# A change to a kernel

A Trainium2 kernel in raw Bass. Each change is traced through the code before it is run; then its result is given, and at the end why.

## The inputs

The reference program's inputs, by name, type and shape:

~~~text
x: float32 [6250, 256]
src: int32 [106250]
dst: int32 [106250]
edge_type_11: int32 [106250]
L0_gnn_weight: float32 [256, 256]
L0_gnn_bias: float32 [256]
L0_gnn_alpha: float32 [11, 1]
L0_mix_Wqkv: float32 [256, 768]
L0_mix_Wout: float32 [256, 256]
L0_mix_gamma: float32 [256]
L0_ffn_sW1: float32 [256, 256]
L0_ffn_sb1: float32 [256]
L0_ffn_sW2: float32 [256, 128]
L0_ffn_sb2: float32 [128]
L0_ffn_sW3: float32 [128, 256]
L0_ffn_sb3: float32 [256]
L0_ffn_eW1: float32 [4, 256, 128]
L0_ffn_eb1: float32 [4, 128]
L0_ffn_eW2: float32 [4, 128, 64]
L0_ffn_eb2: float32 [4, 64]
L0_ffn_eW3: float32 [4, 64, 256]
L0_ffn_eb3: float32 [4, 256]
L0_ffn_gW: float32 [256, 4]
L0_ffn_gb: float32 [4]
~~~

## The kernel

This version passes the check below. Parts that the changes do not touch are left out, as marked.

~~~python
from contextlib import ExitStack
import concourse.bass as bass
from concourse import mybir
F32 = mybir.dt.float32
I32 = mybir.dt.int32
ALU = mybir.AluOpType
ACT = mybir.ActivationFunctionType
AX = mybir.AxisListType
P = 128
EPS = 1e-5
HEADS = 8
COL_SHIFT, ROW_SHIFT, ID_BITS, REL_MASK = 4, 17, 13, 15
ID_MASK = (1 << ID_BITS) - 1
BIAS = 1 << 30
PAD_ROW = 8000
class Tally:
    def __init__(self, eng, sem):
        self.eng, self.sem, self.count = eng, sem, 0
    def mark(self, ins):
        ins.then_inc(self.sem, 1)
# ... lines 21 to 26 stand in the diff
    per = tally.count - start
    with eng.Fori(first + 1, end) as i:
        if per:
            tally.count = i * per + (start - first * per)
        body(i, True)
    tally.count = start + per * (end - first)
def program(nc, x, src, dst, edge_type, gnn_w, gnn_b, alpha, wqkv, wout, gamma,
            sw1, sb1, sw2, sb2, sw3, sb3, ew1, eb1, ew2, eb2, ew3, eb3, gw, gb, out):
    N, D = x.shape
    E = src.shape[0]
    R = alpha.shape[0]
    K2 = D // P
    U = 125
    UNITS = N // U
    PAIRS = UNITS // 2
    DH = D // HEADS
    SCALE = float(DH) ** -0.5
    NE, EH1, EH2 = ew1.shape[0], ew1.shape[2], ew2.shape[2]
# ... lines 45 to 49 left out
    COLS = (1 << BITS) // P
    BLOCKS = COLS // P
    TILES = -(-MSGS // P)
    RING = 16
    HALF = RING // 2
    SUMS = 4
    LAG = 4
    BODIES = -(-TILES // RING)
    WIDE = -(-(N + P) // D) * D
    CHUNK = 10
# ... lines 60 to 62 left out
    GT0 = D + U
    with ExitStack() as ctx:
        def sb(name, shape, dt=F32):
            return ctx.enter_context(nc.sbuf_tensor(name, shape, dt))
        def sem(name):
            return ctx.enter_context(nc.semaphore(name))
# ... lines 69 to 72 left out
        base_dram = nc.dram_tensor("base_dram", (N, D), F32).ap()
        bank = [ctx.enter_context(nc.psum_tensor(f"bank{i}", [P, 512], F32)) for i in range(8)]
        wqkv_s = sb("wqkv_s", [P, K2, 3 * D])
        wout_s = sb("wout_s", [P, K2, D])
        gnnw_s = sb("gnnw_s", [P, K2, D])
        sw1_s = sb("sw1_s", [P, K2, D])
        sw2_s = sb("sw2_s", [P, K2, P])
        sw3_s = sb("sw3_s", [P, D])
        ew1_s = sb("ew1_s", [P, K2, NE, EH1])
        ew2_s = sb("ew2_s", [P, NE, EH2])
        ew3_s = sb("ew3_s", [P, NE // 2, D])
        gw_s = sb("gw_s", [P, K2, NE])
        sb1_s = sb("sb1_s", [P, K2])
        sb2_s = sb("sb2_s", [P, 1])
        eb1_s = sb("eb1_s", [P, NE])
        eb2_s = sb("eb2_s", [P, NE // 2])
        b5_s = sb("b5_s", [NE + 1, D])
        gamma_b = sb("gamma_b", [P, D])
        gnnb_b = sb("gnnb_b", [P, D])
        gb_b = sb("gb_b", [P, NE])
        alpha_b = sb("alpha_b", [P, R])
        ident = sb("ident", [P, P])
# ... lines 95 to 99 left out
        before = sb("before", [P, NE, NE])
        expert_i = sb("expert_i", [NE, 2, 2, EH2], I32)
        spread = sb("spread", [NE, NE // 2, P])
        carrier = sb("carrier", [P, 1])
        newton = sb("newton", [P, 2])
        mdif = sb("mdif", [P, 2])
        half_pow = sb("half_pow", [P, 1])
        nodes = sb("nodes", [P, WIDE])
        xin = sb("xin", [P, 2, D])
        xnt = sb("xnt", [P, 2, K2, U])
        t0 = sb("t0", [P, 2, D])
        t1 = sb("t1", [P, 2, D])
        t2 = sb("t2", [P, 2, D])
        stats = sb("stats", [P, 2, 6])
        mv = sb("mv", [P, 2, 2])
        rstd = sb("rstd", [P, 2, 1])
        n_stat = sem("n_stats")
        head = sb("head", [P, 2, 3, HEADS])
# ... lines 118 to 123 left out
        h1t = sb("h1t", [P, 2, K2, U])
        h2t = sb("h2t", [P, 2, U])
        t3t = sb("t3t", [P, 2, K2, U])
        e1t = sb("e1t", [P, 2, NE, U])
        e2t = sb("e2t", [P, 2, NE // 2, U])
        e2g = sb("e2g", [P, 2, NE // 2, U])
        g5 = sb("g5", [P, 2, NE + 1])
        g5t = sb("g5t", [NE + 1, 2, U])
        gs = sb("gs", [P, 2, 8, NE])
        gsq = sb("gsq", [P, 2, 3, NE, NE])
        sort_a = sb("sort_a", [P, COLS])
        sort_b = sb("sort_b", [P, COLS])
        agg = sb("agg", [P, K2, WIDE])
# ... lines 137 to 150 left out
        var_all = sb("var_all", [P, UNITS])
        dif_all = sb("dif_all", [P, UNITS])
        rstd_all = sb("rstd_all", [P, UNITS])
        first = sb("first", [1, COLS], I32)
        cols = sb("cols", [P, RING], I32)
        s_w = sem("weights_loaded")
        s_e = sem("edges_loaded")
        s_const = sem("constants_made")
        s_constv = sem("constants_made_dve")
        s_v = sem("dve_order")
        s_pl = sem("pool_order")
        s_xl = [sem(f"x_loaded{s}") for s in range(2)]
# ... lines 163 to 168 stand in the diff
                             "n_xn_stored", "n_xnt_stored0", "n_xnt_stored1", "n_agg_zeroed"))
        n_tstore = [n_tstore0, n_tstore1]
        b_ld = [sem(f"b_x_loaded{s}") for s in range(2)]
        b_st = [sem(f"b_xb_stored{s}") for s in range(2)]
        b_sum = sem("b_xb")
        s_order = {e: sem(f"{e}_order") for e in ("sp", "act", "pe")}
        m_neg, m_row, m_rowc = (sem(n) for n in ("neg_kmax", "neg_kmax_row", "neg_kmax_row_copied"))
        c_kv, c_exp, c_v, c_ctx, c_end = (sem(n) for n in ("c_kv", "c_kexp", "c_v", "c_context", "c_context_ended"))
        w_ctx, w_mm, w_done = (sem(n) for n in ("w_context_copied", "w_product", "mix_w_ready"))
        q_q, q_sub, q_exp, q_norm, q_tr, q_trc, q_o, q_var, q_rstd, q_ln, q_base = (sem(n) for n in (
            "q_q", "q_shifted", "q_exp", "q_softmax", "q_transposed", "q_t", "q_mix", "q_var", "q_rstd",
            "q_layernorm", "q_base"))
        s_turn, s_eva, s_key = sem("sort_blocks_turned"), sem("sort_blocks_copied"), sem("sort_turn_wanted")
        g_idx, g_mm, g_hot, g_acc = (sem(n) for n in ("columns_ready", "tile_summed", "one_hot", "accumulated"))
        g_in = [sem(f"gathered{j}") for j in range(RING)]
        f_ag, f_y, f_var, f_rstd, f_zn, f_tr, f_znt, f_h, f_relu, f_2, f_h2, f_e2, f_log, f_gl, f_ge = (
            sem(n) for n in ("f_agg", "f_y", "f_var", "f_rstd", "f_zn", "f_turned", "f_znt", "f_layer1",
                             "f_relu1", "f_layer2", "f_relu2s", "f_relu2e", "f_logits", "f_gatelogits", "f_gateexp"))
        f_p, f_pe, f_g, f_gt, f_gtc, f_gb, f_e2g, f_o, f_res = (sem(n) for n in (
# ... lines 188 to 207 left out
        def _(sp):
# ... lines 209 to 240 left out
            def rows_of(u):
                return u * U if isinstance(u, int) else sp.snap(u * U)
            t = Tally(sp, s_order["sp"])
            def p1(c, warm):
                at = c * CHUNK if not warm else sp.snap(c * CHUNK)
# ... lines 246 to 252 left out
                sp.dma_start(xn_dram.rearrange("(u p) d -> p u d", p=U)[:, bass.ds(at, CHUNK), :],
                             x_all[0:U, bass.ds(at, CHUNK), :]).then_inc(n_store, 16)
            repeat(sp, t, p1, 0, CHUNKS)
            def xb(b, warm):
                at = [rows_of(2 * b + s) for s in range(2)]
                for s in range(2):
                    if warm:
                        sp.wait_ge(b_sum, 2 * b + s - 1)
                    sp.dma_start(xin[0:U, s], x[bass.ds(at[s], U), :]).then_inc(b_ld[s], 16)
                for s in range(2):
                    sp.wait_ge(b_sum, 2 * b + s + 1)
                    sp.dma_start(xb_dram[bass.ds(at[s], U), :], t2[0:U, s]).then_inc(b_st[s], 16)
            repeat(sp, t, xb, 0, PAIRS)
            for s in range(2):
                sp.wait_ge(n_tstore[s], 16 * CHUNKS)
                sp.wait_ge(b_st[s], 16 * PAIRS)
            def load_xnt(b, freed, count, warm):
                at = 2 * b if not warm else sp.snap(2 * b)
                if count is not None:
                    sp.wait_ge(freed, count)
                sp.dma_start(xnt[:].rearrange("p s k n -> p s (k n)"),
                             xnt_dram[:, bass.ds(at, 2), :]).then_inc(s_tl, 16)
# ... lines 275 to 277 left out
            def p3(b, warm):
                at = [rows_of(2 * b + s) for s in range(2)]
                if warm:
                    load_xnt(b, q_q, 2 * b, warm)
                else:
                    load_xnt(b, c_kv, UNITS, warm)
                for s in range(2):
                    if warm:
                        sp.wait_ge(q_base, 2 * b)
                    sp.dma_start(xin[0:U, s], xb_dram[bass.ds(at[s], U), :]).then_inc(s_xl[s], 16)
                for s in range(2):
                    sp.wait_ge(q_base, 2 * b + s + 1)
                    sp.dma_start(base_dram[bass.ds(at[s], U), :], t2[0:U, s]).then_inc(s_stored[s], 16)
# ... lines 291 to 308 stand in the diff
            t.mark(pool.memset(ident[:], 0.0))
            t.mark(pool.memset(ones[:], 1.0))
            t.mark(pool.memset(half_pow[:], -0.5))
            pool.memset(zeros[:], 0.0).then_inc(s_const, 1)
            t.mark(pool.memset(g5[:], 1.0))
            t.mark(pool.memset(before[:], 1.0))
            t.settle()
            pool.affine_select(out=ident[:], in_=ident[:], compare_op=ALU.not_equal, fill=1.0, base=0,
                               pattern=[[-1, P]], channel_multiplier=1).then_inc(s_const, 1)
            pool.affine_select(out=before[:], in_=before[:], compare_op=ALU.is_gt, fill=0.0, base=0,
                               pattern=[[1, NE], [-1, NE]], channel_multiplier=0).then_inc(s_const, 1)
            pool.iota(iota_p[:], [[0, 1]], base=0, channel_multiplier=1).then_inc(s_const, 1)
            pool.iota(expert_i[:], [[2, 2], [1, 2], [0, EH2]], base=0, channel_multiplier=-1).then_inc(s_const, 1)
# ... lines 322 to 328 left out
            def xb(b, warm):
                for s in range(2):
# ... lines 331 to 333 left out
                    pool.tensor_tensor(t2[0:U, s], xin[0:U, s], gnnb_b[0:U], ALU.add).then_inc(b_sum, 1)
            repeat(pool, t, xb, 0, PAIRS)
            pool.wait_ge(n_store, 16 * CHUNKS)
            pool.wait_ge(n_cp, UNITS)
            pool.memset(agg[:], 0.0).then_inc(n_zero, 1)
            for s in range(2):
                pool.wait_ge(n_tstore[s], 16 * CHUNKS)
            pool.wait_ge(n_kt, UNITS)
            def gathers(i, warm):
                for j in range(RING):
                    if j % HALF == 0:
                        t.settle()
                        pool.wait_ge(g_idx, 2 * i + j // HALF + 1)
# ... lines 347 to 351 left out
        def _(act):
# ... lines 353 to 375 left out
            act.copy(nkrow[:], bank[2][0:1, 0:D].rearrange("p (k n) -> p k n", k=K2)).then_inc(m_rowc, 1)
            for n, (to, signs) in enumerate(turns):
                for q in range(2):
                    act.wait_ge(s_turn, 4 * n + q + 1)
                    for lo, hi, sc in signs[q]:
                        last = act.activation((sort_a, sort_b)[to][:, lo:hi], bank[q][:, lo - 512 * q:hi - 512 * q],
                                              ACT.Copy, scale=sc)
                    last.then_inc(s_eva, 1)
            def p2(b, warm):
                for s in range(2):
# ... lines 386 to 389 left out
                    act.activation(t0[0:U, s], bank[4 + s][0:U, 0:D], ACT.Exp).then_inc(c_exp, 1)
                    act.copy(t1[0:U, s], bank[4 + s][0:U, D:2 * D]).then_inc(c_v, 1)
            repeat(act, t, p2, 0, PAIRS)
            def p3(b, warm):
                for s in range(2):
                    u = 2 * b + s
                    act.wait_ge(q_sub, u + 1)
                    if warm:
                        act.wait_ge(q_tr, u - 1)
                    for h in range(HEADS):
                        last = act.activation(t0[0:U, s, h * DH:(h + 1) * DH], bank[4 + s][0:U, h * DH:(h + 1) * DH],
                                              ACT.Exp, bias=head[0:U, s, 2, h:h + 1])
                    last.then_inc(q_exp, 1)
                for s in range(2):
                    u = 2 * b + s
                    act.wait_ge(q_tr, u + 1)
                    if warm:
# ... lines 407 to 445 stand in the diff
            def do(ins):
                t.mark(ins)
                t.settle()
            V = nc.vector
            dve.wait_ge(s_const, 7)
            dve.wait_ge(s_w, 16 * (NW + 1))
            for b in range(7):
                t.mark(V.tensor_scalar(bit_i[:, b:b + 1], iota_p[:], b, 1, ALU.logical_shift_right, ALU.bitwise_and))
            t.mark(V.memset(kmax[:], -3.0e38))
            t.mark(V.tensor_scalar(spread[:].rearrange("e q p -> e (q p)"),
                                   expert_i[:].rearrange("e q h g -> e (q h g)"), 0.0, None, ALU.is_equal))
            t.settle()
# ... lines 458 to 476 left out
            at = 0
            nready = 0
            def compare(j, k, negated=False, ready=False):
# ... lines 480 to 497 left out
                for n, (y, x0, x1, op) in enumerate(todo):
                    if negated:
                        ins = V.scalar_tensor_tensor(y, x1, -1.0, x0, ALU.mult, op)
# ... lines 501 to 590 left out
            def accumulate(tile, j, r0):
# ... lines 592 to 594 left out
                V.tensor_tensor(window, bank[j % SUMS][:, 0:K2 * P].rearrange("p (k n) -> p k n", k=K2), window,
                                ALU.add).then_inc(g_acc, 1)
            def firsts(tile, count):
                _, vals = nc.values_load_multi_w_load_instructions(
                    first[0:1, bass.ds(tile, count)], engines=[dve.engine], min_val=0, max_val=N - 1,
                    skip_runtime_bounds_check_because="clamped to the last node when unpacked, and rows are not negative")
                return vals
            def gather_body(i, started, beside):
                before_rows = firsts(RING * i - LAG, LAG) if started else None
                for q in range(RING // LAG):
                    rows = firsts(RING * i + q * LAG, LAG)
                    for m in range(LAG):
                        j = q * LAG + m
                        tile = RING * i + j
                        V.tensor_scalar(hot[:, j], nodes[:, bass.ds(rows[m], P)], row_f[:, bass.ds(tile, 1)],
                                        wgt[:, bass.ds(tile, 1)], ALU.is_equal, ALU.mult).then_inc(g_hot, 1)
                        if before_rows:
                            accumulate(tile - LAG, (j - LAG) % RING, before_rows[m])
                        if j in beside:
                            beside[j]()
                    if q == 0 and started:
                        unpack_cols(RING * i + HALF, HALF)
                    if q == 2:
                        unpack_cols(RING * i + RING, 0)
                    before_rows = rows
            repeat(dve, t, lambda i, warm: gather_body(i, warm, {}), 0, PAIRS)
            dve.wait_ge(c_end, K2)
            for h in range(HEADS):
                k, p0 = h // 4, DH * (h % 4)
                t.mark(V.tensor_copy(ctx_t[p0:p0 + DH, k, p0:p0 + DH], bank[6 + k][p0:p0 + DH, h * DH:(h + 1) * DH]))
            for k in range(K2):
                t.mark(V.reciprocal(ksum_r[:, k:k + 1], bank[6 + k][:, D:D + 1]))
            t.settle()
            V.tensor_scalar(ksum_r[:], ksum_r[:], SCALE, None, ALU.mult).then_inc(w_ctx, 1)
            dve.wait_ge(w_ctx, 1)
            dve.wait_ge(w_mm, 1)
# ... lines 631 to 649 stand in the diff
                t.mark(V.tensor_scalar(mean, mean, 0.5, None, ALU.mult))
# ... lines 651 to 673 stand in the diff
                dve.wait_ge(q_ln, 2 * b + 2)
                for s in range(2):
                    dve.wait_ge(s_xl[s], 16 * b + 16)
                    dve.wait_ge(s_stored[s], 16 * b)
                    V.scalar_tensor_tensor(t2[0:U, s], t1[0:U, s], rstd[0:U, s], xin[0:U, s], ALU.mult,
                                           ALU.add).then_inc(q_base, 1)
            def p3_steps(b, warm):
                def heads_max():
                    for s in range(2):
                        q = bank[4 + s][0:U, 0:D].rearrange("p (h d) -> p h d", h=HEADS)
                        dve.wait_ge(q_q, 2 * b + s + 1)
                        t.mark(V.tensor_reduce(head[0:U, s, 0], q, AX.X, ALU.max))
                    t.settle()
                    for s in range(2):
                        V.tensor_scalar(head[0:U, s, 2], head[0:U, s, 0], -1.0, None, ALU.mult).then_inc(q_sub, 1)
                def heads_scale():
                    for s in range(2):
                        e = t0[0:U, s].rearrange("p (h d) -> p h d", h=HEADS)
                        dve.wait_ge(q_exp, 2 * b + s + 1)
                        do(V.tensor_reduce(head[0:U, s, 0], e, AX.X, ALU.add))
                        do(V.reciprocal(head[0:U, s, 1], head[0:U, s, 0]))
                        V.tensor_tensor(e, e, head[0:U, s, 1].unsqueeze(2).to_broadcast([U, HEADS, DH]),
                                        ALU.mult).then_inc(q_norm, 1)
                steps = {6: heads_max, 11: heads_scale}
                if warm:
                    steps[3] = lambda: mix_norm(b - 1)
                return steps
# ... lines 701 to 761 stand in the diff
            pe.wait_ge(s_const, 7)
            pe.wait_ge(s_w, 16 * (NW + 1))
            def turn_unit(src_ap, s, to, o, done):
                for k in range(K2):
                    last = pe.transpose(to[:, o + k * U:o + k * U + U], src_ap[:, k * P:(k + 1) * P], ident[0:U, 0:U])
                last.then_inc(done, 1)
            t = Tally(pe, s_order["pe"])
            def p1(c, warm):
                for m in range(CHUNK + 1):
                    u = c * CHUNK + m
# ... lines 772 to 776 left out
                    if m >= 1:
# ... lines 778 to 780 left out
                        for f in range(K2):
                            for k in range(K2):
                                last = M(bank[3 + (m - 1) % 5][:, f * U:f * U + U],
                                         wqkv_s[:, k, D + f * P:D + f * P + P], xnt_ring[:, m - 1, k],
                                         start=(k == 0), stop=(k == K2 - 1))
                        last.then_inc(n_kt, 1)
            repeat(pe, t, p1, 0, CHUNKS)
            pe.wait_ge(m_neg, 1)
            for k in range(K2):
                last = pe.transpose(bank[2][0:1, k * P:(k + 1) * P], nkmax[:, k:k + 1], ident[:])
            last.then_inc(m_row, 1)
            pe.wait_ge(m_rowc, 1)
            for n, (to, _) in enumerate(turns):
                pe.wait_ge(s_key, n + 1)
                for q in range(4):
                    for c in range(4 * q, 4 * q + 4):
                        last = pe.transpose(bank[q][:, (c - 4 * q) * P:(c - 4 * q + 1) * P],
                                            (sort_a, sort_b)[1 - to][:, c * P:(c + 1) * P], ident[:])
                    last.then_inc(s_turn, 1)
            def sums(i, started, beside):
                for j in range(RING):
                    tile = RING * i + j
                    if j in beside:
                        beside[j]()
                    pe.wait_ge(g_in[j], 16 * i + 16)
                    pe.wait_ge(g_hot, tile + 1)
                    if started or j >= SUMS:
                        pe.wait_ge(g_acc, tile - SUMS + 1)
                    elif j == 0:
                        pe.wait_ge(s_eva, 2 * len(turns))
                    for k in range(K2):
                        last = M(bank[j % SUMS][:, k * P:(k + 1) * P], gath[:, j, k * P:(k + 1) * P], hot[:, j],
                                 start=True, stop=True)
                    last.then_inc(g_mm, 1)
            def p2_steps(b, warm):
# ... lines 816 to 828 left out
                def context():
                    for s in range(2):
# ... lines 831 to 833 left out
                        for k in range(K2):
                            M(bank[6 + k][:, 0:D], t1[0:U, s, k * P:(k + 1) * P], t0[0:U, s],
                              start=not warm and s == 0, stop=False, skip_group_check=True)
                            last = M(bank[6 + k][:, D:D + 1], t0[0:U, s, k * P:(k + 1) * P], ones[0:U, 0:1],
                                     start=False, stop=False, skip_group_check=True)
                        last.then_inc(c_ctx, 1)
# ... lines 840 to 847 left out
            for k in range(K2):
                last = M(bank[4][:, k * D:k * D + D], ctx_t[:, k], wout_s[:, k], start=True, stop=True)
            last.then_inc(w_mm, 1)
            pe.wait_ge(w_done, K2)
            def p3_steps(b, warm):
                def query():
                    pe.wait_ge(s_tl, 16 * (PAIRS + 1) + 16 * b)
                    for s in range(2):
                        if warm:
                            pe.wait_ge(q_trc, 2 * b + s - 1)
                        for k in range(K2):
                            last = M(bank[4 + s][0:U, 0:D], xnt[:, s, k], wqkv_s[:, k, 0:D], start=(k == 0),
                                     stop=(k == K2 - 1))
                        last.then_inc(q_q, 1)
                def turn_query():
                    for s in range(2):
                        pe.wait_ge(q_norm, 2 * b + s + 1)
                        turn_unit(t0[0:U, s], s, bank[4 + s], 0, q_tr)
                def mix():
                    for s in range(2):
                        pe.wait_ge(q_trc, 2 * b + s + 1)
                        if warm:
                            pe.wait_ge(q_ln, 2 * b)
                        for k in range(K2):
                            last = M(bank[6 + s][0:U, 0:D], h1t[:, s, k], mix_w[:, k], start=(k == 0),
                                     stop=(k == K2 - 1))
# ... lines 874 to 935 stand in the diff
        "L0_ffn_gW", "L0_ffn_gb"]
def kernel(**inputs):
    import numpy as _np
    import concourse.bacc as _bacc
    from concourse import mybir as _mybir
    from concourse.bass_utils import run_bass_kernel_spmd as _run
    nc = _bacc.Bacc("TRN2", target_bir_lowering=False, num_devices=1)
    arrays, args = {}, []
    for name in _INS:
        a = _np.ascontiguousarray(inputs[name])
        arrays[f"in_{name}_dram"] = a
        args.append(nc.dram_tensor(f"in_{name}_dram", a.shape, _mybir.dt.from_np(a.dtype), kind="ExternalInput").ap())
    shape = inputs["x"].shape
# ... lines 949 to 952 left out
~~~

## The check

Each version is built for the chip and then run in the instruction-level simulator with its race detector on. The run must end, and the outputs must be finite and agree with the reference within bounds. A version can fail by a data race, a semaphore race, a deadlock, NaN or inf, wrong values, a read of memory that it has not written, or a refusal by the build. The simulator fills memory that was never written with NaN and refuses most reads of bytes that still belong to an earlier tile.

## Change 1, to the kernel above

~~~diff
--- before.py
+++ after.py
@@ -21,6 +21,22 @@
         self.count = self.count + 1
     def settle(self):
         self.eng.wait_ge(self.sem, self.count)
+class FinalUnits:
+    def __init__(self, nc, eng, first_rows, ring, unit_rows, units):
+        self.nc, self.eng, self.first_rows, self.ring = nc, eng, first_rows, ring
+        self.unit_rows, self.units = unit_rows, units
+        self.begun = eng.alloc_register(f"units_begun_{eng.engine.name}")
+        eng.reg_mov(self.begun, 0)
+    def next(self):
+        return self.eng.snap(self.begun, min_val=0, max_val=self.units - 1)
+    def begin(self):
+        self.eng.reg_add(self.begun, self.begun, 1)
+    def due(self, i, n):
+        _, rows = self.nc.values_load_multi_w_load_instructions(
+            self.first_rows[0:1, bass.ds(i * self.ring, 1)], engines=[self.eng.engine], min_val=0,
+            max_val=self.unit_rows * self.units - 1,
+            skip_runtime_bounds_check_because="clamped to the last node when unpacked, and rows are not negative")
+        return self.eng.If(n * self.unit_rows + (self.unit_rows - 1) < rows[0])
 def repeat(eng, tally, body, first, end):
     start = tally.count
     body(first, False)
@@ -163,6 +179,7 @@
         s_tl = sem("xt_pair_loaded")
         s_stored = [sem(f"stored{s}") for s in range(2)]
         s_tstored = [sem(f"t_stored{s}") for s in range(2)]
+        f_order = sem("final_order")
         s_x = [sem(f"x_loaded_chunk{c}") for c in range(CHUNKS)]
         n_var, n_rstd, n_xn, n_cp, n_tr, n_trc, n_kt, n_kmax, n_store, n_tstore0, n_tstore1, n_zero = (
             sem(n) for n in ("n_var", "n_rstd", "n_xn", "n_copied", "n_transposed", "n_xnt", "n_kt", "n_kmax",
@@ -291,18 +308,22 @@
             repeat(sp, t, p3, 0, PAIRS)
             for s in range(2):
                 sp.wait_ge(s_stored[s], 16 * PAIRS)
-            def p5(b, warm):
-                at = [rows_of(2 * b + s) for s in range(2)]
-                for s in range(2):
-                    if warm:
-                        sp.wait_ge(f_res, 2 * b + s - 1)
-                    sp.dma_start(xin[0:U, s], base_dram[bass.ds(at[s], U), :]).then_inc(s_xl[s], 16)
-                for s in range(2):
-                    sp.wait_ge(f_res, 2 * b + s + 1)
-                    sp.dma_start(out[bass.ds(at[s], U), :], t2[0:U, s]).then_inc(s_stored[s], 16)
-            repeat(sp, t, p5, 0, PAIRS)
-            for s in range(2):
-                sp.wait_ge(s_stored[s], 32 * PAIRS)
+            sp.wait_ge(g_idx, 2)
+            final = FinalUnits(nc, sp, first, RING, U, UNITS)
+            def load_base(n):
+                at = sp.snap(n * U)
+                sp.wait_ge(q_base, n + UNITS)
+                sp.dma_start(xin[0:U, 0], base_dram[bass.ds(at, U), :]).then_inc(s_xl[0], 16)
+                final.begin()
+            with sp.Fori(2 * PAIRS, BODIES) as i:
+                n = final.next()
+                with final.due(i, n):
+                    load_base(n)
+            with sp.Fori(0, UNITS) as i:
+                n = final.next()
+                with sp.If(n < UNITS):
+                    load_base(n)
+            sp.wait_ge(s_stored[0], 16 * PAIRS + 16 * UNITS)
         @block.gpsimd
         def _(pool):
             t = Tally(pool, s_pl)
@@ -407,39 +428,48 @@
                         act.wait_ge(q_o, u - 1)
                     act.copy(h1t[:, s], bank[4 + s][:, 0:K2 * U].rearrange("p (k n) -> p k n", k=K2)).then_inc(q_trc, 1)
             repeat(act, t, p3, 0, PAIRS)
-            def p5(b, warm):
-                for s in range(2):
-                    u = 2 * b + s
-                    if warm:
-                        act.wait_ge(f_y, u - 1)
-                    else:
-                        act.wait_ge(g_acc, RING * BODIES)
-                    act.copy(xnt[:, s], agg[:, :, bass.ds(u * U, U)]).then_inc(f_ag, 1)
-                    act.wait_ge(f_tr, u + 1)
-                    if warm:
-                        act.wait_ge(f_h, u - 1)
-                    act.copy(t3t[:, s], bank[s][:, D:D + K2 * U].rearrange("p (k n) -> p k n", k=K2)).then_inc(f_znt, 1)
-                    act.wait_ge(f_gl, u + 1)
-                    act.activation(gs[0:U, s, 1], gs[0:U, s, 0], ACT.Exp).then_inc(f_ge, 1)
-                    act.wait_ge(f_h, u + 1)
-                    if warm:
-                        act.wait_ge(f_2, u - 1)
-                    for k in range(K2):
-                        act.activation(h1t[:, s, k], bank[2 + s][:, k * U:k * U + U], ACT.Relu,
-                                       bias=sb1_s[:, k:k + 1])
-                    for e in range(NE):
-                        last = act.activation(e1t[:, s, e], bank[4 + s][:, e * U:e * U + U], ACT.Relu,
-                                              bias=eb1_s[:, e:e + 1])
-                    last.then_inc(f_relu, 1)
-                    act.wait_ge(f_p, u + 1)
-                    act.activation(gs[0:U, s, 4], gs[0:U, s, 3], ACT.Exp).then_inc(f_pe, 1)
-                    act.wait_ge(f_2, u + 1)
-                    if warm:
-                        act.wait_ge(f_o, u - 1)
-                    act.activation(h2t[:, s], bank[2 + s][:, D:D + U], ACT.Relu, bias=sb2_s[:, 0:1]).then_inc(f_h2, 1)
-                    act.wait_ge(f_gt, u + 1)
-                    act.copy(g5t[:, s], bank[2 + s][0:NE + 1, GT0:GT0 + U]).then_inc(f_gtc, 1)
-            repeat(act, t, p5, 0, PAIRS)
+            final = FinalUnits(nc, act, first, RING, U, UNITS)
+            def weights_out(n):
+                act.wait_ge(f_gt, n)
+                act.copy(g5t[:, 0], bank[5][0:NE + 1, GT0:GT0 + U]).then_inc(f_gtc, 1)
+            def result_out(n):
+                at = n * U - U if isinstance(n, int) else act.snap(nc.s_assert_within(n * U - U, 0, N - U))
+                act.wait_ge(f_res, n)
+                act.dma_start(out[bass.ds(at, U), :], t2[0:U, 0]).then_inc(s_stored[0], 16)
+            def unit(i, n):
+                with act.If(n > 0):
+                    weights_out(n)
+                act.wait_ge(g_acc, i * RING)
+                act.copy(xnt[:, 0], agg[:, :, bass.ds(n * U, U)]).then_inc(f_ag, 1)
+                with act.If(n > 0):
+                    result_out(n)
+                act.wait_ge(f_tr, n + 1)
+                act.copy(t3t[:, 0], bank[4][:, D:D + K2 * U].rearrange("p (k n) -> p k n", k=K2)).then_inc(f_znt, 1)
+                act.wait_ge(f_h, n + 1)
+                for k in range(K2):
+                    act.activation(h1t[:, 0, k], bank[5][:, k * U:k * U + U], ACT.Relu, bias=sb1_s[:, k:k + 1])
+                for e in range(NE):
+                    last = act.activation(e1t[:, 0, e], bank[6][:, e * U:e * U + U], ACT.Relu, bias=eb1_s[:, e:e + 1])
+                last.then_inc(f_relu, 1)
+                act.wait_ge(f_gl, n + 1)
+                act.activation(gs[0:U, 0, 1], gs[0:U, 0, 0], ACT.Exp).then_inc(f_ge, 1)
+                act.wait_ge(f_p, n + 1)
+                act.activation(gs[0:U, 0, 4], gs[0:U, 0, 3], ACT.Exp).then_inc(f_pe, 1)
+                act.wait_ge(f_2, n + 1)
+                act.activation(h2t[:, 0], bank[5][:, D:D + U], ACT.Relu, bias=sb2_s[:, 0:1]).then_inc(f_h2, 1)
+                final.begin()
+            for s in range(2):
+                act.wait_ge(s_stored[s], 16 * PAIRS)
+            with act.Fori(2 * PAIRS, BODIES) as i:
+                n = final.next()
+                with final.due(i, n):
+                    unit(i, n)
+            with act.Fori(0, UNITS) as i:
+                n = final.next()
+                with act.If(n < UNITS):
+                    unit(BODIES, n)
+            weights_out(UNITS)
+            result_out(UNITS)
         @block.vector
         def _(dve):
             t = Tally(dve, s_v)
@@ -631,19 +661,16 @@
             for k in range(K2):
                 V.tensor_scalar(mix_w[:, k], bank[4][:, k * D:k * D + D], ksum_r[:, k:k + 1], None,
                                 ALU.mult).then_inc(w_done, 1)
-            def inverse_root(y, v):
-                a = newton[0:U, 0:v.shape[-1]]
-                do(V.tensor_scalar(y.bitcast(I32), v.bitcast(I32), 1, None, ALU.logical_shift_right))
-                do(V.tensor_scalar(y.bitcast(I32), y.bitcast(I32), -1.0, float(0x5F3759DF), ALU.mult, ALU.add))
-                for _ in range(3):
-                    do(V.tensor_tensor(a, y, y, ALU.mult))
-                    do(V.scalar_tensor_tensor(a, a, -0.5, v, ALU.mult, ALU.mult))
-                    do(V.scalar_tensor_tensor(y, a, 1.5, y, ALU.add, ALU.mult))
-            def moments(src0, src1):
-                t.mark(V.bn_stats(stats[0:U, 0], src0))
-                do(V.bn_stats(stats[0:U, 1], src1))
-                st = stats[0:U]
-                mean, var, dif = mv[0:U, :, 0], mv[0:U, :, 1], mdif[0:U]
+            def moments(t, units):
+                def do(ins):
+                    t.mark(ins)
+                    t.settle()
+                for q, unit in enumerate(units):
+                    t.mark(V.bn_stats(stats[0:U, q], unit))
+                t.settle()
+                w = len(units)
+                st = stats[0:U, 0:w]
+                mean, var, dif = mv[0:U, 0:w, 0], mv[0:U, 0:w, 1], mdif[0:U, 0:w]
                 t.mark(V.tensor_tensor(mean, st[:, :, 1], st[:, :, 4], ALU.add))
                 t.mark(V.tensor_tensor(dif, st[:, :, 1], st[:, :, 4], ALU.subtract))
                 do(V.tensor_tensor(var, st[:, :, 2], st[:, :, 5], ALU.add))
@@ -651,23 +678,17 @@
                 do(V.scalar_tensor_tensor(dif, dif, 0.25, dif, ALU.mult, ALU.mult))
                 do(V.scalar_tensor_tensor(var, var, 1.0 / D, dif, ALU.mult, ALU.add))
                 do(V.tensor_scalar(var, var, EPS, None, ALU.add))
-                inverse_root(rstd[0:U, :, 0], var)
-            def moments1(src0):
-                do(V.bn_stats(stats[0:U, 0], src0))
-                st = stats[0:U, 0]
-                mean, var, dif = mv[0:U, 0, 0:1], mv[0:U, 0, 1:2], mdif[0:U, 0:1]
-                t.mark(V.tensor_tensor(mean, st[:, 1:2], st[:, 4:5], ALU.add))
-                t.mark(V.tensor_tensor(dif, st[:, 1:2], st[:, 4:5], ALU.subtract))
-                do(V.tensor_tensor(var, st[:, 2:3], st[:, 5:6], ALU.add))
-                t.mark(V.tensor_scalar(mean, mean, 0.5, None, ALU.mult))
-                do(V.scalar_tensor_tensor(dif, dif, 0.25, dif, ALU.mult, ALU.mult))
-                do(V.scalar_tensor_tensor(var, var, 1.0 / D, dif, ALU.mult, ALU.add))
-                do(V.tensor_scalar(var, var, EPS, None, ALU.add))
-                inverse_root(rstd[0:U, 0], var)
+                y, a = rstd[0:U, 0:w, 0], newton[0:U, 0:w]
+                do(V.tensor_scalar(y.bitcast(I32), var.bitcast(I32), 1, None, ALU.logical_shift_right))
+                do(V.tensor_scalar(y.bitcast(I32), y.bitcast(I32), -1.0, float(0x5F3759DF), ALU.mult, ALU.add))
+                for _ in range(3):
+                    do(V.tensor_tensor(a, y, y, ALU.mult))
+                    do(V.scalar_tensor_tensor(a, a, -0.5, var, ALU.mult, ALU.mult))
+                    do(V.scalar_tensor_tensor(y, a, 1.5, y, ALU.add, ALU.mult))
             def mix_norm(b):
                 for s in range(2):
                     dve.wait_ge(q_o, 2 * b + s + 1)
-                moments(bank[6][0:U, 0:D], bank[7][0:U, 0:D])
+                moments(t, [bank[6][0:U, 0:D], bank[7][0:U, 0:D]])
                 for s in range(2):
                     V.scalar_tensor_tensor(t1[0:U, s], bank[6 + s][0:U, 0:D], mv[0:U, s, 0:1], gamma_b[0:U],
                                            ALU.subtract, ALU.mult).then_inc(q_ln, 1)
@@ -701,61 +722,89 @@
             gather_body(PAIRS, True, p3_steps(0, False))
             repeat(dve, t, lambda i, warm: gather_body(i, True, p3_steps(i - PAIRS, True)), PAIRS + 1, 2 * PAIRS)
             mix_norm(PAIRS - 1)
-            repeat(dve, t, lambda i, warm: gather_body(i, True, {}), 2 * PAIRS, BODIES)
+            final = FinalUnits(nc, dve, first, RING, U, UNITS)
+            f = Tally(dve, f_order)
+            HEAD_STEPS = 35
+            def experts(n):
+                dve.wait_ge(f_2, n)
+                for q in range(NE // 2):
+                    last = V.tensor_scalar(e2t[:, 0, q], bank[7][:, q * U:q * U + U], eb2_s[:, q:q + 1], 0.0,
+                                           ALU.add, ALU.max)
+                last.then_inc(f_e2, 1)
+                dve.wait_ge(f_e2, n)
+                dve.wait_ge(f_gb, n)
+                V.tensor_tensor(e2g[:, 0], e2t[:, 0], bank[6][:, 0:2 * U].rearrange("p (q n) -> p q n", q=2),
+                                ALU.mult).then_inc(f_e2g, 1)
+            def result(n):
+                dve.wait_ge(f_o, n)
+                dve.wait_ge(s_stored[0], n * 16 + (16 * PAIRS - 16))
+                V.tensor_tensor(t2[0:U, 0], bank[7][0:U, 0:D], t1[0:U, 0], ALU.add).then_inc(f_res, 1)
+            def residual(n):
+                f.count = n * HEAD_STEPS
+                dve.wait_ge(f_y, n + 1)
+                dve.wait_ge(s_xl[0], n * 16 + (16 * PAIRS + 16))
+                V.tensor_tensor(t1[0:U, 0], bank[4][0:U, 0:D], xin[0:U, 0], ALU.add).then_inc(q_base, 1)
+                dve.wait_ge(q_base, n + (UNITS + 1))
+                moments(f, [t1[0:U, 0]])
+                V.tensor_scalar(t0[0:U, 0], t1[0:U, 0], mv[0:U, 0, 0:1], rstd[0:U, 0], ALU.subtract,
+                                ALU.mult).then_inc(f_zn, 1)
+            def gates(n):
+                def do(ins):
+                    f.mark(ins)
+                    f.settle()
+                g = gs[0:U, 0]
+                h = head[0:U, 0, 0]
+                dve.wait_ge(f_log, n + 1)
+                do(V.tensor_tensor(g[:, 0], bank[4][0:U, 0:NE], gb_b[0:U], ALU.add))
+                do(V.tensor_reduce(h[:, 0:1], g[:, 0], AX.X, ALU.max))
+                V.tensor_scalar(g[:, 0], g[:, 0], h[:, 0:1], None, ALU.subtract).then_inc(f_gl, 1)
+                dve.wait_ge(f_ge, n + 1)
+                do(V.tensor_reduce(h[:, 0:1], g[:, 1], AX.X, ALU.add))
+                do(V.reciprocal(h[:, 1:2], h[:, 0:1]))
+                V.tensor_scalar(g[:, 3], g[:, 1], h[:, 1:2], None, ALU.mult).then_inc(f_p, 1)
+                dve.wait_ge(f_p, n + 1)
+                mine = g[:, 3].unsqueeze(2).to_broadcast([U, NE, NE])
+                other = g[:, 3].unsqueeze(1).to_broadcast([U, NE, NE])
+                sq = gsq[0:U, 0]
+                f.mark(V.tensor_tensor(sq[:, 0], other, mine, ALU.is_gt))
+                do(V.tensor_tensor(sq[:, 1], other, mine, ALU.is_equal))
+                do(V.tensor_tensor(sq[:, 1], sq[:, 1], before[0:U], ALU.mult))
+                do(V.tensor_tensor(sq[:, 2], sq[:, 1], sq[:, 0], ALU.add))
+                do(V.tensor_reduce(g[:, 5], sq[:, 2], AX.X, ALU.add))
+                dve.wait_ge(f_pe, n + 1)
+                do(V.scalar_tensor_tensor(g[:, 6], g[:, 5], 1.5, g[:, 4], ALU.is_lt, ALU.mult))
+                do(V.tensor_reduce(h[:, 2:3], g[:, 6], AX.X, ALU.add))
+                do(V.reciprocal(h[:, 3:4], h[:, 2:3]))
+                V.tensor_scalar(g5[0:U, 0, 0:NE], g[:, 6], h[:, 3:4], None, ALU.mult).then_inc(f_g, 1)
+            def after_first(n, step):
+                def run():
+                    with dve.If(n > 0):
+                        step(n)
+                return run
+            def unit_steps(n):
+                def both():
+                    after_first(n, result)()
+                    residual(n)
+                return {3: after_first(n, experts), 9: both, 14: lambda: gates(n)}
+            with dve.Fori(2 * PAIRS, BODIES) as i:
+                n = final.next()
+                with final.due(i, n):
+                    gather_body(i, True, unit_steps(n))
+                    final.begin()
+                with dve.Else():
+                    gather_body(i, True, {})
             rows = firsts(RING * BODIES - LAG, LAG)
             for m in range(LAG):
                 accumulate(RING * BODIES - LAG + m, RING - LAG + m, rows[m])
-            def p5(b, warm):
-                for s in range(2):
-                    u = 2 * b + s
-                    dve.wait_ge(f_y, u + 1)
-                    dve.wait_ge(s_xl[s], 16 * (PAIRS + 1) + 16 * b)
-                    do(V.tensor_tensor(t1[0:U, s], bank[s][0:U, 0:D], xin[0:U, s], ALU.add))
-                    moments1(t1[0:U, s])
-                    if warm:
-                        dve.wait_ge(f_tr, u - 1)
-                    V.tensor_scalar(t0[0:U, s], t1[0:U, s], mv[0:U, 0, 0:1], rstd[0:U, 0], ALU.subtract,
-                                    ALU.mult).then_inc(f_zn, 1)
-                    g = gs[0:U, s]
-                    h = head[0:U, s, 0]
-                    dve.wait_ge(f_log, u + 1)
-                    do(V.tensor_tensor(g[:, 0], bank[s][0:U, 0:NE], gb_b[0:U], ALU.add))
-                    do(V.tensor_reduce(h[:, 0:1], g[:, 0], AX.X, ALU.max))
-                    V.tensor_scalar(g[:, 0], g[:, 0], h[:, 0:1], None, ALU.subtract).then_inc(f_gl, 1)
-                    dve.wait_ge(f_ge, u + 1)
-                    do(V.tensor_reduce(h[:, 0:1], g[:, 1], AX.X, ALU.add))
-                    do(V.reciprocal(h[:, 1:2], h[:, 0:1]))
-                    V.tensor_scalar(g[:, 3], g[:, 1], h[:, 1:2], None, ALU.mult).then_inc(f_p, 1)
-                    dve.wait_ge(f_p, u + 1)
-                    mine = g[:, 3].unsqueeze(2).to_broadcast([U, NE, NE])
-                    other = g[:, 3].unsqueeze(1).to_broadcast([U, NE, NE])
-                    sq = gsq[0:U, s]
-                    t.mark(V.tensor_tensor(sq[:, 0], other, mine, ALU.is_gt))
-                    do(V.tensor_tensor(sq[:, 1], other, mine, ALU.is_equal))
-                    do(V.tensor_tensor(sq[:, 1], sq[:, 1], before[0:U], ALU.mult))
-                    do(V.tensor_tensor(sq[:, 2], sq[:, 1], sq[:, 0], ALU.add))
-                    do(V.tensor_reduce(g[:, 5], sq[:, 2], AX.X, ALU.add))
-                    dve.wait_ge(f_pe, u + 1)
-                    do(V.scalar_tensor_tensor(g[:, 6], g[:, 5], 1.5, g[:, 4], ALU.is_lt, ALU.mult))
-                    do(V.tensor_reduce(h[:, 2:3], g[:, 6], AX.X, ALU.add))
-                    do(V.reciprocal(h[:, 3:4], h[:, 2:3]))
-                    if warm:
-                        dve.wait_ge(f_gt, u - 1)
-                    V.tensor_scalar(g5[0:U, s, 0:NE], g[:, 6], h[:, 3:4], None, ALU.mult).then_inc(f_g, 1)
-                    dve.wait_ge(f_2, u + 1)
-                    for q in range(NE // 2):
-                        last = V.tensor_scalar(e2t[:, s, q], bank[6][:, q * U:q * U + U], eb2_s[:, q:q + 1], 0.0,
-                                               ALU.add, ALU.max)
-                    last.then_inc(f_e2, 1)
-                    dve.wait_ge(f_gb, u + 1)
-                    if warm:
-                        dve.wait_ge(f_o, u - 1)
-                    V.tensor_tensor(e2g[:, s], e2t[:, s], bank[6][:, D:D + 2 * U].rearrange("p (q n) -> p q n", q=2),
-                                    ALU.mult).then_inc(f_e2g, 1)
-                    dve.wait_ge(f_o, u + 1)
-                    dve.wait_ge(s_stored[s], 16 * PAIRS + 16 * b)
-                    V.tensor_tensor(t2[0:U, s], bank[7][0:U, 0:D], t1[0:U, s], ALU.add).then_inc(f_res, 1)
-            repeat(dve, t, p5, 0, PAIRS)
+            with dve.Fori(0, UNITS) as i:
+                n = final.next()
+                with dve.If(n < UNITS):
+                    steps = unit_steps(n)
+                    for j in sorted(steps):
+                        steps[j]()
+                    final.begin()
+            experts(UNITS)
+            result(UNITS)
         @block.tensor
         def _(pe):
             M = nc.tensor.matmul
@@ -874,62 +923,82 @@
                         last.then_inc(q_o, 1)
                 return {1: query, 12: turn_query, 15: mix}
             repeat(pe, t, lambda i, warm: sums(i, True, p3_steps(i - PAIRS, warm)), PAIRS, 2 * PAIRS)
-            repeat(pe, t, lambda i, warm: sums(i, True, {}), 2 * PAIRS, BODIES)
-            def p5(b, warm):
-                for s in range(2):
-                    u = 2 * b + s
-                    pe.wait_ge(f_ag, u + 1)
-                    if warm:
-                        pe.wait_ge(f_gl, u - 1)
-                    else:
-                        pe.wait_ge(g_acc, RING * BODIES)
+            final = FinalUnits(nc, pe, first, RING, U, UNITS)
+            def turn_weights(n):
+                pe.wait_ge(f_g, n)
+                pe.wait_ge(f_h2, n)
+                pe.transpose(bank[5][0:NE + 1, GT0:GT0 + U], g5[0:U, 0], ident[0:U, 0:U]).then_inc(f_gt, 1)
+            def spread_weights(n):
+                pe.wait_ge(f_gtc, n)
+                for q in range(NE // 2):
+                    last = M(bank[6][:, q * U:q * U + U], spread[:, q], g5t[0:NE, 0], start=True, stop=True)
+                last.then_inc(f_gb, 1)
+            def mlp_out(n):
+                pe.wait_ge(f_e2g, n)
+                M(bank[7][0:U, 0:D], h2t[:, 0], sw3_s[:], start=True, stop=False)
+                M(bank[7][0:U, 0:D], g5t[:, 0], b5_s[:], start=False, stop=False)
+                for q in range(NE // 2):
+                    last = M(bank[7][0:U, 0:D], e2g[:, 0, q], ew3_s[:, q], start=False, stop=(q == 1))
+                last.then_inc(f_o, 1)
+            def graph_out(n):
+                pe.wait_ge(f_ag, n + 1)
+                for k in range(K2):
+                    last = M(bank[4][0:U, 0:D], xnt[:, 0, k], gnnw_s[:, k], start=(k == 0), stop=(k == K2 - 1))
+                last.then_inc(f_y, 1)
+            def turn_z(n):
+                pe.wait_ge(f_zn, n + 1)
+                turn_unit(t0[0:U, 0], 0, bank[4], D, f_tr)
+            def first_layers(n):
+                pe.wait_ge(f_znt, n + 1)
+                for k in range(K2):
+                    last = M(bank[4][0:U, 0:NE], t3t[:, 0, k], gw_s[:, k], start=(k == 0), stop=(k == K2 - 1))
+                last.then_inc(f_log, 1)
+                for p in range(K2):
                     for k in range(K2):
-                        last = M(bank[s][0:U, 0:D], xnt[:, s, k], gnnw_s[:, k], start=(k == 0), stop=(k == K2 - 1))
-                    last.then_inc(f_y, 1)
-                    pe.wait_ge(f_zn, u + 1)
-                    turn_unit(t0[0:U, s], s, bank[s], D, f_tr)
-                    pe.wait_ge(f_znt, u + 1)
-                    if warm:
-                        pe.wait_ge(f_gtc, u - 1)
-                        pe.wait_ge(f_relu, u - 1)
+                        M(bank[5][:, p * U:p * U + U], sw1_s[:, k, p * P:p * P + P], t3t[:, 0, k],
+                          start=(k == 0), stop=(k == K2 - 1))
+                for e in range(NE):
                     for k in range(K2):
-                        last = M(bank[s][0:U, 0:NE], t3t[:, s, k], gw_s[:, k], start=(k == 0),
+                        last = M(bank[6][:, e * U:e * U + U], ew1_s[:, k, e], t3t[:, 0, k], start=(k == 0),
                                  stop=(k == K2 - 1))
-                    last.then_inc(f_log, 1)
-                    for f in range(K2):
-                        for k in range(K2):
-                            M(bank[2 + s][:, f * U:f * U + U], sw1_s[:, k, f * P:f * P + P], t3t[:, s, k],
-                              start=(k == 0), stop=(k == K2 - 1))
-                    for e in range(NE):
-                        for k in range(K2):
-                            last = M(bank[4 + s][:, e * U:e * U + U], ew1_s[:, k, e], t3t[:, s, k], start=(k == 0),
-                                     stop=(k == K2 - 1))
-                    last.then_inc(f_h, 1)
-                    pe.wait_ge(f_relu, u + 1)
-                    for k in range(K2):
-                        M(bank[2 + s][:, D:D + U], sw2_s[:, k], h1t[:, s, k], start=(k == 0), stop=(k == K2 - 1))
-                    pe.wait_ge(f_e2g, u)
-                    for e in range(NE):
-                        p0 = EH2 * (e % 2)
-                        last = M(bank[6][p0:p0 + EH2, (e // 2) * U:(e // 2) * U + U], ew2_s[:, e], e1t[:, s, e],
-                                 start=True, stop=True)
-                    last.then_inc(f_2, 1)
-                    pe.wait_ge(f_g, u + 1)
-                    pe.wait_ge(f_h2, u + 1)
-                    pe.transpose(bank[2 + s][0:NE + 1, GT0:GT0 + U], g5[0:U, s], ident[0:U, 0:U]).then_inc(f_gt, 1)
-                    pe.wait_ge(f_gtc, u + 1)
-                    pe.wait_ge(f_e2, u + 1)
-                    for q in range(NE // 2):
-                        last = M(bank[6][:, D + q * U:D + q * U + U], spread[:, q], g5t[0:NE, s], start=True, stop=True)
-                    last.then_inc(f_gb, 1)
-                    pe.wait_ge(f_res, u)
-                    M(bank[7][0:U, 0:D], h2t[:, s], sw3_s[:], start=True, stop=False)
-                    M(bank[7][0:U, 0:D], g5t[:, s], b5_s[:], start=False, stop=False)
-                    pe.wait_ge(f_e2g, u + 1)
-                    for q in range(NE // 2):
-                        last = M(bank[7][0:U, 0:D], e2g[:, s, q], ew3_s[:, q], start=False, stop=(q == 1))
-                    last.then_inc(f_o, 1)
-            repeat(pe, t, p5, 0, PAIRS)
+                last.then_inc(f_h, 1)
+            def second_layers(n):
+                pe.wait_ge(f_relu, n + 1)
+                for k in range(K2):
+                    M(bank[5][:, D:D + U], sw2_s[:, k], h1t[:, 0, k], start=(k == 0), stop=(k == K2 - 1))
+                for e in range(NE):
+                    p0 = EH2 * (e % 2)
+                    last = M(bank[7][p0:p0 + EH2, (e // 2) * U:(e // 2) * U + U], ew2_s[:, e], e1t[:, 0, e],
+                             start=True, stop=True)
+                last.then_inc(f_2, 1)
+            def after_first(n, step):
+                def run():
+                    with pe.If(n > 0):
+                        step(n)
+                return run
+            def unit_steps(n):
+                def both():
+                    after_first(n, mlp_out)()
+                    graph_out(n)
+                return {0: after_first(n, turn_weights), 1: after_first(n, spread_weights), 5: both,
+                        11: lambda: turn_z(n), 12: lambda: first_layers(n), 15: lambda: second_layers(n)}
+            with pe.Fori(2 * PAIRS, BODIES) as i:
+                n = final.next()
+                with final.due(i, n):
+                    sums(i, True, unit_steps(n))
+                    final.begin()
+                with pe.Else():
+                    sums(i, True, {})
+            with pe.Fori(0, UNITS) as i:
+                n = final.next()
+                with pe.If(n < UNITS):
+                    steps = unit_steps(n)
+                    for j in sorted(steps):
+                        steps[j]()
+                    final.begin()
+            turn_weights(UNITS)
+            spread_weights(UNITS)
+            mlp_out(UNITS)
 _INS = ["x", "src", "dst", "edge_type_11", "L0_gnn_weight", "L0_gnn_bias", "L0_gnn_alpha", "L0_mix_Wqkv",
         "L0_mix_Wout", "L0_mix_gamma", "L0_ffn_sW1", "L0_ffn_sb1", "L0_ffn_sW2", "L0_ffn_sb2", "L0_ffn_sW3",
         "L0_ffn_sb3", "L0_ffn_eW1", "L0_ffn_eb1", "L0_ffn_eW2", "L0_ffn_eb2", "L0_ffn_eW3", "L0_ffn_eb3",
~~~

### Trace

1. Inventory of the diff.
- `FinalUnits`: a per-engine register `units_begun`, `next`, `begin`, and `due`, which compares `n*U+124` with `first[16i]`.
- Semaphores: adds `f_order`.
- SP: p5 becomes `load_base(n)`, using `xin[:,0]`, `s_xl[0]` and `q_base`; the final wait is on `s_stored[0]`.
- Activation: `weights_out`, `result_out` and `unit`, on slot 0 and banks 4, 5, 6, with the output DMA issued here.
- Vector: `moments(t, units)` replaces three helpers. `experts`, `result`, `residual` and `gates` run beside `gather_body`, with a new tally `f` and `HEAD_STEPS = 35`.
- Tensor: seven helpers on banks 4 to 7 beside `sums`, then a tail loop.

2. Sizes. `PAD_ROW = 8000` suggests N = 8000, so UNITS = 64 and PAIRS = 32. With D = 256, `GT0` is 381 and `GT0 + U` is 506, inside a 512-word bank.

3. Is a unit complete when it is declared due? `due` needs `n*125+124 < first[16i]`, and Activation waits `g_acc` for `i * RING` before copying `agg` columns `n*U..n*U+124`. If tile starts ascend, later windows begin above those columns, so concurrent accumulates do not touch the bytes. With first rows clamped to 7999, unit 63 needs 7999 < 7999, so it falls to the tail loop. At least the last unit is always left there.

4. SP counts. After p3, `q_base` is 64 and `s_xl[0]` is 512. Load 0 waits `q_base >= 64` and brings `s_xl[0]` to 528. `residual(0)` waits `0*16 + 512 + 16 = 528` and raises `q_base` to 65. Load 1 waits 65. These agree.

5. Store counts. `result(1)` waits `16 + 512 - 16 = 512`, then `result_out(1)` stores and gives 528, and `result(2)` waits 528. SP finally waits 512 + 1024, which matches 64 stores. Activation waits for 512 on both slots before its first output DMA, so two issuers do not mix on `s_stored[0]`.

6. Banks. Bank 4: `graph_out(n)` overwrites what `gates(n-1)` read, and `turn_weights(n)` waited `f_g >= n`. Bank 5: `turn_weights` waits `f_h2`, and `first_layers(n)` follows `spread_weights`' `f_gtc`. Bank 6: `spread_weights` waits `f_gtc`, which Activation issues after its relu reads; `first_layers` follows `mlp_out`'s `f_e2g`. Bank 7: `second_layers(n)` waits `f_relu >= n+1`, and Activation had waited `f_res >= n` in `result_out` before that. The `sums` banks are 0 to 3, disjoint from these.

7. Does the interleaving with the gather close a cycle? In a due body i the Vector engine at j=3 has accumulated tile 16i-1, so `g_acc` is 16i and Activation can issue `f_ag`. `experts(n)` waits `f_gb`, posted at Tensor step 1. Tensor sum 0 needs `g_acc >= 16i-3`, posted by Vector at j=0. Tensor step 5 needs `f_e2g` (Vector j=3) and `f_ag`. Vector j=9 needs `f_o` and `f_y` from Tensor step 5. Tensor 11 and 12 need `f_zn` (j=9) and `f_znt`. Vector j=14 needs `f_log` from step 12, then `f_ge` after `f_relu`, then `f_pe`. No cycle arises from this ordering alone.

8. Does the tally `f` match its semaphore? `residual(n)` sets `f.count = n * HEAD_STEPS`, that is 35n, and every later `settle` waits `f_order` for that base plus the marks so far. The semaphore must therefore rise by exactly 35 per unit. `f_order` is raised only through `f.mark`.

9. Marks in `moments(f, [t1[0:U, 0]])`, with one unit: `bn_stats` 1; mean 2; dif 3; var 4; mean by 0.5 (the unchanged line between the hunks) 5; dif squared 6; var with dif 7; EPS 8. Root: shift 9, magic constant 10, then three rounds of three, giving 19. The closing `tensor_scalar` goes to `f_zn`, not `f_order`.

10. Marks in `gates`: gate bias add 20; max reduce 21; the subtraction goes to `f_gl`. Sum reduce 22; reciprocal 23; the product goes to `f_p`. `is_gt` 24; `is_equal` 25; times `before` 26; add 27; reduce to `g[:, 5]` 28; `scalar_tensor_tensor` 29; reduce 30; reciprocal 31. The last product goes to `f_g`.

11. The constant says 35 and the code yields 31. Could anything else add four? `experts` increments `f_e2` and `f_e2g`, `result` increments `f_res`, and `residual` itself increments `q_base` and `f_zn`. `gather_body` itself marks no tally, and `f` is created after it. `mix_norm` passes `t`, not `f`. Had two `bn_stats` been passed the total would be 32, still not 35. Nothing supplies the rest.

12. First trips by hand. Unit 0: base 0, waits from 1 to 31, all met; `f_order` ends at 31. Unit 1: `f.count` becomes 35; `bn_stats` is marked, so the count is 36 and the semaphore 32. `t.settle()` in `moments` is `dve.wait_ge(f_order, 36)`. The only engine that raises `f_order` is the Vector engine, which is now blocked at that wait. A later unit would be worse: unit 2 would wait 71 against 63.

13. Consequence: `f_zn` stays at 1. Tensor stops in `turn_z(1)` at `f_zn >= 2`, Activation at `f_tr >= 2`, and SP after load 1, or in load 2 once it waits `q_base >= 67` against 66. Nothing is left to move. This happens on every schedule once unit 1 starts, whether in the gather loop or in the tail loop.

14. Remaining places. `next` states `max_val = units - 1`, while the tail loop reads the register at 64 once all units are begun. How the builder or simulator treats that bound is not shown, and at run time it would come after unit 1. `unpack_cols` lies in left-out lines, so whether it marks `t` inside the new Fori cannot be told. In `both`, `result` reads `t1` just before `residual` writes it on the same queue; the Trainium skill's "VectorE: DVE Perf Modes" page warns of same-engine read-after-write, and this is a write after a read, for which it states no failure. It cannot outrank the hang.

15. Weighing. The handshakes, banks and DMA counts balance, but the per-unit stride of `f_order` is 35 where 31 increments occur. The forecast is a hang at the first `settle` of unit 1, certain on every order. The `max_val` bound is the only candidate for an earlier build refusal and is unsupported by the printed lines.

Verdict before the run: it deadlocks (chance of passing: 4 in 100).

### Result

The version failed with a data race.

~~~text
RaceCondition: Single-core race (core 0)
WRITE(t1) without proper synchronization with prior op READ(t1) which is DVE instruction #3428, but this WRITE is only synchronized with DVE instructions through #3425.
Prior Instruction I-4233 : DVE TensorTensor wait:S[stored0]>=R[DVE_tmp_4230] out=[dt.float32@t2_set:[[512, 125], [1, 256]]] in=[dt.float32@bank7_set:[[512, 125], [1, 256]], dt.float32@t1_set:[[512, 125], [1, 256]]] op=AluOpType.add  update:S[f_result]++1
Current Instruction I-4244 : DVE TensorTensor wait:S[x_loaded0]>=R[DVE_tmp_4241] out=[dt.float32@t1_set:[[512, 125], [1, 256]]] in=[dt.float32@bank4_set:[[512, 125], [1, 256]], dt.float32@xin_set:[[512, 125], [1, 256]]] op=AluOpType.add  update:S[q_base]++1
~~~

## Trying a fix

The current instruction I-4244 writes t1 in `residual(n)`. The prior I-4233, DVE instruction #3428, reads t1 in `result(n)`. Step 14 names the pair but dismisses it. The waits before the write, on `f_y` and `s_xl[0]`, cover no completion of `result(n)`; the message puts the write's cover at #3425. The change set this off by calling `result(n)` immediately before `residual(n)` on one `t1[0:U, 0]`. `residual` must wait `f_res >= n` before writing, which is trivially met at n = 0 and needs no new semaphore. The race stops the run before the hang of steps 8 to 13: `moments` marks 19 and `gates` 12, so `f_order` rises by 31 per unit, and `HEAD_STEPS` must be 31.

~~~diff
--- before.py
+++ after.py
@@ -725,5 +725,5 @@
             final = FinalUnits(nc, dve, first, RING, U, UNITS)
             f = Tally(dve, f_order)
-            HEAD_STEPS = 35
+            HEAD_STEPS = 31
             def experts(n):
                 dve.wait_ge(f_2, n)
@@ -742,4 +742,5 @@
             def residual(n):
                 f.count = n * HEAD_STEPS
+                dve.wait_ge(f_res, n)
                 dve.wait_ge(f_y, n + 1)
                 dve.wait_ge(s_xl[0], n * 16 + (16 * PAIRS + 16))
~~~

`result(n)` raises `f_res` to n on the same queue, so the new wait orders the read before the write and closes no cycle. With 31, unit 1 first settles at 32, the value reached. Slots, banks and other counts balance on a recount. The main risks are `next`, whose stated maximum is 63 while the tail loop reads 64, and left-out `unpack_cols`, which may mark the older tally in the new loop. Chance of passing: 66 in 100.

The patched version read memory that it had not written, or went out of bounds.

~~~text
OOBError: RegAP byte_offset=6400000 out of bounds for memref base_dram with byte size max_offset=6400000
~~~

### A second try, on top of the first

The first fault is gone and one it hid shows: neither race nor hang stopped the run. At 6400000 bytes, `base_dram` with D = 256 holds N = 6250 rows, so UNITS = 50. The offset 6400000 is row 6250, the start of unit 50, which `load_base` reaches after waiting `q_base >= 100`, the total of 50 plus 50 residuals. So the tail's `sp.If(n < UNITS)` let n = 50 through. `next` declares at most `units - 1`, which makes that comparison look always true, so the builder likely dropped the guard. The register does reach 50. The bound must be `units`; the same call feeds all four tail guards. SP's address then needs its narrower range stated inside the guard, as `result_out` already does.

~~~diff
--- before.py
+++ after.py
@@ -29,5 +29,5 @@
         eng.reg_mov(self.begun, 0)
     def next(self):
-        return self.eng.snap(self.begun, min_val=0, max_val=self.units - 1)
+        return self.eng.snap(self.begun, min_val=0, max_val=self.units)
     def begin(self):
         self.eng.reg_add(self.begun, self.begun, 1)
@@ -312,5 +312,5 @@
             final = FinalUnits(nc, sp, first, RING, U, UNITS)
             def load_base(n):
-                at = sp.snap(n * U)
+                at = sp.snap(nc.s_assert_within(n * U, 0, N - U))
                 sp.wait_ge(q_base, n + UNITS)
                 sp.dma_start(xin[0:U, 0], base_dram[bass.ds(at, U), :]).then_inc(s_xl[0], 16)
~~~

With a maximum of 50, `n < UNITS` must be decided at run time, so a trip at n = 50 does nothing on any engine. The only other address, `agg` at `n * U`, ends at 6375, inside WIDE = 6400, and `result_out` asserts its own range. The risks are an assertion that the build treats differently on SP, or a late fault in the last unit's draining that no run has yet reached. Chance of passing: 80 in 100.

The patched version passed the check.

The run confirms the order on `f_res`, the count 31 and the bound 50 together; the patched version was not run on a chip. It cures the race. It gives up the chance that `residual(n)` starts its add before `result(n)` completes. The "stated maximum is 63" and "reads 64" of the first forecast are false: these are 49 and 50. The dropped guard stays an inference, since bound and assertion changed together.

## Why change 1 failed

The rule for the first fault comes from its message: for the race detector, program order on the Vector engine does not order one compute instruction's write after an earlier one's read. `graph_out(n)` needs `f_ag`, which Activation posts before `result_out(n)` waits `f_res`, and `load_base` waits only `q_base`. So neither route reaches the read's completion.

The old p5 was covered. SP waited `f_res >= 2 * b + s - 1` before loading `xin[0:U, s]`, and Vector waited that load in `s_xl[s]` before writing `t1[0:U, s]`, last read two units earlier.

The second fault's rule: a range declared for a register must hold every value it takes, or a guard built on it cannot be relied on. The old p5 had a fixed number of trips and needed no guard.

For the chip, the Trainium skill's "VectorE: DVE Perf Modes" page reports stale reads on trn2 for a same-engine read-after-write with no semaphore. This fault is a write-after-read, and whether it does harm on a chip is not settled here.

The trace in hindsight. Step 14 went wrong. It found the exact pair, "`result` reads `t1` just before `residual` writes it on the same queue", then dropped it because it took the skill page's warning to concern a read after a write. Listing what `residual` waits for and tracing each wait back to `f_res` would have shown no edge, as would listing the removed SP wait on `f_res`.

The count in steps 9 to 12 holds: 31 marks against 35. The hang itself was not run, but with 31 the second run got far enough for SP to pass `q_base >= 100`. Step 15 ranked it wrongly: in unit 1, `result(1)` and the `t1` write both come before the first `f.settle`, which waits for 36. Its sentence that the handshakes balance is false too, since no handshake covers `t1`.

Step 2 guessed N = 8000 from `PAD_ROW`; N is 6250, UNITS 50 and PAIRS 25, so the sums built on 64 and 32 in steps 3 to 5 and 14 change their numbers. Step 13 also misstates SP: load 2 waits `2 + 50 = 52`, which `residual(1)` supplies. The load that would block is load 3, at 53 against 52. Its stop for Tensor, `turn_z(1)`, holds only in the tail loop. In a gather body Vector would be blocked at j=9 with `g_hot` at 16i+10, so Tensor would stop at sum 10, which waits for 16i+11, before it reached step 11.

Step 14 rightly doubted `max_val = units - 1` and rightly placed it after unit 1. Step 15 weighed it only as a build refusal, while it surfaced as an address out of bounds.

To carry over. Where one engine reads a buffer and later writes it, as here once a change cuts two slots to one, look for a wait before the write that leads back to the completion of the read. Then rank faults by which instruction of the same unit runs first, and check that a register's declared range holds its value on the trip that a guard is meant to skip.
